# A change to a kernel

A Trainium2 kernel in raw Bass. Each change is traced through the code before it is run; then its result is given, and at the end why.

## The inputs

From the reference program:

~~~python
kernel_name = 'mk_gnn_resnorm_d4_gnn_r16_a76f2f'
~~~

The reference program's inputs, by name, type and shape:

~~~text
x: float32 [6250, 256]
src: int32 [100000]
dst: int32 [100000]
edge_attr_128: float32 [100000, 128]
edge_weight: float32 [100000]
L0_gnn_W: float32 [256, 256]
L0_gnn_b: float32 [256]
L1_gnn_W1: float32 [256, 256]
L1_gnn_b1: float32 [256]
L1_gnn_W2: float32 [256, 256]
L1_gnn_b2: float32 [256]
L1_gnn_eps: float32 []
L1_gnn_gamma: float32 [256]
L1_gnn_beta: float32 [256]
L2_gnn_eps: float32 [1]
L2_gnn_W1: float32 [256, 256]
L2_gnn_b1: float32 [256]
L2_gnn_g1: float32 [256]
L2_gnn_be1: float32 [256]
L2_gnn_W2: float32 [256, 256]
L2_gnn_b2: float32 [256]
L2_gnn_g2: float32 [256]
L2_gnn_be2: float32 [256]
L3_gnn_w_W: float32 [256, 256]
L3_gnn_w_b: float32 [256]
L3_gnn_ew_W: float32 [128, 256]
L3_gnn_ew_b: float32 [256]
L3_gnn_a_W: float32 [768, 1]
L3_gnn_a_b: float32 [1]
~~~

## The kernel

This version passes the check below. Parts that the changes do not touch are left out, as marked.

~~~python
from contextlib import ExitStack
import concourse.bass as bass
from concourse import mybir
P = 128
ALU = mybir.AluOpType
ACT = mybir.ActivationFunctionType
F32 = mybir.dt.float32
I32 = mybir.dt.int32
BF16 = mybir.dt.bfloat16
F32R = mybir.dt.float32r
U8 = mybir.dt.uint8
AX_X = mybir.AxisListType.X
N_NODES = 6250
N_EDGES = 100000
D = 256
D_EDGE = 128
KC = D // P
T = -(-N_NODES // P)
LAST = N_NODES - (T - 1) * P
NPAD = T * P
COLS = 784
EP = N_EDGES // COLS
TAIL = N_EDGES - EP * COLS
EVEN = EP // 16 * 16
SLOPE = 0.2
LN_EPS = 1e-5
BN_EPS = 1e-5
G = 8
RG = 4
R = G * RG
BIN = 16
FULL = BIN * P
SLOTS = T * BIN
SUMS = SLOTS + T
GROUPS = SLOTS // G
# ... lines 36 to 38 left out
ITERS = -(-MOST_SLOTS // R)
SLOTS3 = ITERS * R
GROUPS3 = SLOTS3 // G
RG3 = 5
R3 = G * RG3
HALF = G // 2
FRONT = P
# ... lines 46 to 50 left out
UC = 7
CH = SLOTS // UC
CB = T // UC
RS = 3
WS = 2 * D
RINGS = (RS, RS, RG, RG3)
# ... lines 57 to 76 left out
HW = D + 1
SB = 4
NB = -(-T // SB)
NJ = -(-T // 2)
JOB_LAG = 3
JOBS_INSIDE = ITERS - JOB_LAG
assert RG3 > JOB_LAG and ITERS % RG3 == 1 and ITERS > 2 * RG3
assert T % 2 and all((2 * j + 3) * BIN + 2 * j + 2 <= R * (j + JOB_LAG) for j in range(JOBS_INSIDE))
assert JOBS_INSIDE == ROUNDS - 1 == NJ - 2
# ... lines 86 to 91 stand in the diff
    if not isinstance(n, int) or n > 0:
        eng.wait_ge(sem, n)
def rounds(eng, n, body, first=True):
    if first:
        body(0)
# ... lines 97 to 105 left out
def staggered(eng, ahead, behind):
    def body(b, q, nt):
# ... lines 108 to 112 left out
def in_job(j):
    return 1 if isinstance(j, int) and j == NJ - 1 else 2
# ... lines 115 to 117 left out
def all_jobs(eng, body):
    body(0)
    with eng.Fori(1, NJ - 1) as j:
        body(j)
    body(NJ - 1)
# ... lines 123 to 127 left out
def group_of(r, k):
    return r * RG + (k + 2)
def bin_of(r, k):
    return r * 2 + (1 + k // 2)
def sums_until(layer, r, k):
    return r * (2 * BIN + 2) + (layer * SUMS + (BIN + 1) * (1 + k // 2) + (k % 2) * (G + 1))
# ... lines 134 to 141 stand in the diff
    return b, u * RG + k
def edge_rounds(eng, edge_round):
# ... lines 144 to 160 left out
def each_batch(body, first=0, end=NB):
    for b in range(first, end):
        body(b, b % 2, min(SB, T - b * SB))
def gnn_program(nc, a, out):
    with ExitStack() as ctx:
        def sb(name, shape, dt=F32):
            return ctx.enter_context(nc.sbuf_tensor(name, shape, dt))
        table = [nc.dram_tensor(f"table{i}", [NPAD, w], F32).ap() for i, w in enumerate((WS, WS, D, HW))]
        rec_src = nc.dram_tensor("rec_src", [LIST + SPARE, 4], F32).ap()
        rec_dst = nc.dram_tensor("rec_dst", [LIST + SPARE, 2], F32).ap()
        def two_names(name, shape):
            with nc.sbuf_tensor(name, shape, F32) as whole:
                pass
            return whole, sb(name + "_parts", shape, F32R)
        X = sb("X", [P, T, D])
        ACC = sb("ACC", [P, T * D])
        ZT, ZT_parts = two_names("ZT", [P, T * HW])
        meta_src = sb("meta_src", [P, SLOTS, 4])
# ... lines 179 to 186 stand in the diff
        donor = sb("donor", [P, 2, 52], U8)
        W = sb("W", [P, 2 * KC, D])
        bc = sb("bc", [P, 3, D])
        ewW = sb("ewW", [P, D])
        xT, xT_parts = two_names("xT", [P, 2, KC, SB * P])
        z1 = sb("z1", [P, SB * D])
        ident = sb("ident", [P, P])
        iota = sb("iota", [P, P])
        ones = sb("ones", [P, P])
        before = sb("before", [P, P])
# ... lines 197 to 200 left out
        small = sb("small", [P, 6, T])
# ... lines 202 to 218 left out
        acc3 = ACC[:, :].rearrange("p (t w) -> p t w", w=D)
# ... lines 220 to 265 left out
        slot_no = reset
# ... lines 267 to 274 left out
        cols = att[:, :, :].rearrange("p i g -> p (i g)")
        bins = corr[:, :, :].rearrange("p i g -> p (i g)")
# ... lines 277 to 282 left out
        unit_rows = [ZT[:, 0:(UC + 1) * P * f].rearrange("p (c e f) -> p c e f", e=P, f=f) for f in (4, 2)]
# ... lines 284 to 297 left out
        left = z1[:, D:3 * D].rearrange("p (i d) -> p i d", i=2)
        split_rows = flat_dst[:, 400:400 + 2 * WS].rearrange("p (i w) -> p i w", w=WS)
# ... lines 300 to 308 stand in the diff
        def norms(n):
            o = 160 + (2 * SB * 12 if n == 2 else 0)
            return cslot[:, o:o + 2 * SB * 12].rearrange("p (q j s) -> p q j s", q=2, j=SB)
# ... lines 312 to 325 left out
        def slot_sum(j):
            return ps[:, j // 2, (j % 2) * D:(j % 2 + 1) * D]
        def list_home(n, c):
            return (7 if c == UC else c), 0
        def list_3(c, i):
            n = min(P, SLOTS3 - c * P)
# ... lines 332 to 334 left out
        def att_bank(q):
# ... lines 336 to 350 stand in the diff
        sem = {n: ctx.enter_context(nc.semaphore(n)) for n in names.split()}
        gathered = [ctx.enter_context(nc.semaphore(f"gathered{i}")) for i in range(RG3)]
        scattered = [ctx.enter_context(nc.semaphore(f"scattered{i}")) for i in range(SG)]
        ln_var = [ctx.enter_context(nc.semaphore(f"ln_var{i}")) for i in range(5)]
        ln_ready = [ctx.enter_context(nc.semaphore(f"ln_ready{i}")) for i in range(5)]
# ... lines 356 to 361 stand in the diff
        WEIGHTS = [80, 160, 192, 256]
# ... lines 363 to 369 left out
        KEYS_IN = 6 * 16
# ... lines 371 to 377 stand in the diff
        def split_home(j):
            return split_last[j - (NJ - 2)] if isinstance(j, int) and j >= NJ - 2 else split_rows
        def ring_slots_3(e):
# ... lines 381 to 387 stand in the diff
            if isinstance(b, int):
                o = b * SB * HW + k * min(SB, T - b * SB) * P
                return ZT[:, o:o + n]
            return ZT[:, bass.ds(b * (SB * HW) + k * (SB * P), n)]
# ... lines 392 to 394 left out
        def own_tiles(eng, which, at, most=T - 1):
            _, found = nc.values_load_multi_w_load_instructions(
                tile_at[0:1, which, at], engines=(eng,), min_val=0, max_val=most,
                skip_runtime_bounds_check_because="a place holds one of T tiles")
# ... lines 399 to 401 left out
        def place(view, j, i):
            t = j * 2 + i
            one = slice(t, t + 1) if isinstance(t, int) else bass.ds(t, 1)
            return view[:, one, :].rearrange("p o d -> p (o d)")
        def pair(flat, j):
            return flat[:, 2 * j * D:(2 * j + in_job(j)) * D] if isinstance(j, int) else flat[:, bass.ds(j * (2 * D), 2 * D)]
# ... lines 408 to 416 left out
        def _(sp):
# ... lines 418 to 465 left out
                             split_rows[:, 0:n, :]).then_inc(sem["table_in"], 16)
            load_attr(0, 0, AR, 1)
            sp.wait_ge(sem["pool_set"], 1)
# ... lines 469 to 485 left out
            sp.wait_ge(sem["pay_set"], 8)
            whole = FRONT + EP * COLS
# ... lines 488 to 495 left out
            def store_parts(j):
                found = own_tiles(mybir.EngineType.SP, 0, places(j))
                sp.wait_ge(sem["parts_ready"], j + 1)
                for i, t in enumerate(found):
                    sp.dma_start(table[1][bass.ds(t * P, P), :], split_home(j)[:, i, :]).then_inc(sem["table_in"], 16)
            def store_x(layer, which):
                def body(j):
                    found = own_tiles(mybir.EngineType.SP, which, places(j))
# ... lines 504 to 520 stand in the diff
                found = own_tiles(mybir.EngineType.SP, 0, nodes_of(b, nt))
                wait(sp, sem["h_step"], b + 1)
                for j, t in enumerate(found):
                    at = b * SB + j
                    one = slice(at, at + 1) if isinstance(at, int) else bass.ds(at, 1)
                    sp.dma_start(table[3][bass.ds(t * P, P), :],
                                 ht[:, one, :].rearrange("p o w -> p (o w)")).then_inc(sem["table_in"], 16)
            batches(sp, store_h)
            def store_out(j):
                found = own_tiles(mybir.EngineType.SP, 0, places(j), T - 1 if in_job(j) == 1 else T - 2)
                sp.wait_ge(sem["rows_done"], j + (ROWS[3] + 1))
# ... lines 532 to 539 left out
        def _(pool):
            pool.memset(ones[:, :], 1.0).then_inc(sem["consts"], 1)
            pool.memset(ident[:, :], 0.0).then_inc(sem["consts"], 1)
            pool.memset(token[:, :], 0.0).then_inc(sem["consts"], 1)
            pool.iota(iota[:, :], [[1, P]], base=0, channel_multiplier=0,
                      allow_small_or_imprecise_dtypes=True).then_inc(sem["consts"], 1)
            pool.iota(slot_no[:, :], [[1, SLOTS3]], base=0, channel_multiplier=0,
                      allow_small_or_imprecise_dtypes=True).then_inc(sem["consts"], 1)
            pool.iota(lane_no[:, :], [[0, 1]], base=0, channel_multiplier=1,
                      allow_small_or_imprecise_dtypes=True).then_inc(sem["consts"], 1)
            pool.wait_ge(sem["consts"], 6)
# ... lines 551 to 559 left out
            pool.memset(X[:, T - 1, :], 0.0).then_inc(sem["pool_set"], 1)
            pool.memset(steps[:, :, :, 0], 0.0).then_inc(sem["pool_set"], 1)
# ... lines 562 to 564 left out
                                       ALU.is_equal).then_inc(sem["marked"], 1)
            pool.wait_ge(sem["bucket_ready"], 1)
# ... lines 567 to 596 left out
                        pool.wait_ge(sem["pay_set"], 3 if c == 0 else 6)
# ... lines 598 to 610 left out
                    pool.wait_ge(sem["summed"], last * G + G + (last * G + G) // BIN)
# ... lines 612 to 637 left out
            def gather(layer):
                width = HW if layer == 3 else D
                ids = meta[layer]
                pool.wait_ge(sem["table_in"], TABLE_IN[layer])
                wait(pool, sem["summed"], layer * SUMS)
                groups = RINGS[layer]
                depth = groups * G
                def slot(s):
                    if layer < 2:
                        return ring_parts[:, ring_place(layer, s // G) * G + s % G, :].bitcast(I32)
                    return (ring, ring_3)[layer - 2][:, s % depth, 0:width]
                rows = table[layer].bitcast(I32) if layer < 2 else table[layer]
                for s in range(SLOTS3 if layer == 3 else SLOTS):
                    if layer < 2 and s % CH == 0:
# ... lines 652 to 657 stand in the diff
                        pool.wait_ge(sem["h_step"], NB + (RING_TILE + s) // SB - OWN_FIRST_BATCH + 1)
# ... lines 659 to 664 stand in the diff
            pool.wait_ge(sem["fill_in"], FILL_IN)
            scatter_src(0, COLS)
# ... lines 667 to 674 left out
                pool.wait_ge(scattered[k], 16 * COLS // SG)
            fetch_list(0, rec_src)
# ... lines 677 to 682 stand in the diff
            gather(3)
        @block.scalar
        def _(act):
            def copy_pay(columns):
                for f, row in ((2, weight_row), (0, key[1]), (1, key[0])):
                    nc.scalar.copy(pay_src[:, columns, f], row[:, columns]).then_inc(sem["pay_set"], 1)
            def copy_list(f):
                nc.scalar.copy(pay_dst[:, :, f], key[f]).then_inc(sem["pay_set"], 1)
            def count_marks(b):
                act.wait_ge(sem["marked"], b - MARKED + 1)
                nc.scalar.activation(mask[:, b, :], mask[:, b, :], ACT.Copy,
                                     accum_out=small[:, 0, b:b + 1]).then_inc(sem["counted"], 1)
            def own_marks(b0, b1):
                for n in range(b0, b1):
                    nc.scalar.activation(below_out, bucket, ACT.Abs, scale=-1.0, bias=iota[:, n:n + 1]).then_inc(sem["act_may"], 1)
                    act.wait_ge(sem["act_may"], (n - MARKED_END) * 2 + 1)
                    nc.scalar.activation(mask[:, n, :], below_out, ACT.Relu, scale=-1.0, bias=ones[:, 0:1],
                                         accum_out=small[:, 0, n:n + 1]).then_inc(sem["act_may"], 1)
                    act.wait_ge(sem["act_may"], (n - MARKED_END) * 2 + 2)
# ... lines 702 to 713 left out
                ins.then_inc(sem["step_ready"], 1)
            act.wait_ge(sem["consts"], 6)
            act.wait_ge(sem["bucket_ready"], 1)
            own_marks(MARKED_END, MARKED_END + 3)
            act.wait_ge(sem["src_in"], SRC_IN)
# ... lines 719 to 724 left out
            act.wait_ge(sem["wT_psum"], 1)
            act.wait_ge(sem["weights_in"], WEIGHTS[0])
            nc.scalar.copy(W[:, KC:2 * KC, :], ps[:, 6, :].rearrange("p (k d) -> p k d", k=KC)).then_inc(sem["wT_ready"], 1)
# ... lines 728 to 735 left out
            act.wait_ge(sem["marked"], MARKED_END - MARKED + 1)
# ... lines 737 to 747 left out
                act.wait_ge(sem["xT_psum"], j + 1)
# ... lines 749 to 753 left out
                wait(act, sem["table_in"], j * 16)
# ... lines 755 to 775 left out
                            act.wait_ge(sem["bucket_ready"], 2)
# ... lines 777 to 788 left out
                act.wait_ge(sem["table_in"], TABLE_IN[0])
# ... lines 790 to 800 left out
                    act.sem_inc(sem["act_may"], 1)
# ... lines 802 to 804 left out
                    ins.then_inc(sem["rows_done"], 1)
                    if layer == 0:
                        act.wait_ge(sem["table_in"], j * (2 * 16) + TABLE_IN[0])
                        act.sem_inc(sem["act_may"], 1)
# ... lines 809 to 813 left out
                    act.wait_ge(sem["rows_done"], j + (ROWS[layer] + 1))
                    act.sem_inc(sem["act_may"], 1)
                    nc.scalar.activation(pair(ACC, j), ones[:, 0:1].to_broadcast([P, in_job(j) * D]), ACT.Copy,
                                         scale=0.0).then_inc(sem["acc_zeroed"], 1)
# ... lines 818 to 820 left out
                act.wait_ge(sem["xT_psum"], j + (XB[layer] + 1))
# ... lines 822 to 831 left out
            act.wait_ge(sem["tile_ready"], 2)
# ... lines 833 to 868 left out
                wait(act, sem["summed"], sums_until(2, r, k - 1))
# ... lines 870 to 877 left out
                act.sem_inc(sem["act_may"], 1)
# ... lines 879 to 896 left out
                act.sem_inc(sem["act_may"], 1)
# ... lines 898 to 924 left out
                act.sem_inc(sem["act_may"], 1)
# ... lines 926 to 931 left out
                ins.then_inc(sem["rows_done"], 1)
            def node_columns(b, q, nt):
                wait(act, sem["xT_psum"], b + (XB[3] + 1))
# ... lines 935 to 968 left out
                wait(act, sem["summed"], g * G + (3 * SUMS - G))
# ... lines 970 to 974 left out
                act.wait_ge(sem["scale_ready"], j + 1)
                act.sem_inc(sem["act_may"], 1)
# ... lines 977 to 979 left out
                ins.then_inc(sem["acc_scaled"], 1)
# ... lines 981 to 983 left out
                act.sem_inc(sem["act_may"], 1)
# ... lines 985 to 988 left out
                ins.then_inc(sem["rows_done"], 1)
# ... lines 990 to 1020 left out
        def _(pe):
# ... lines 1022 to 1033 left out
                nc.tensor.transpose(ps[0:T, 7, 200:200 + P], row_key, ident[:, :]).then_inc(sem["endT_psum"], 1)
                pe.wait_ge(sem["keys_compared"], n + 1)
                nc.tensor.matmul(ps[0:T, 7, 140:143], later, cols[0:T, 0:3], start=True, stop=True)
                nc.tensor.matmul(ps[0:T, 7, 143:145], giving, cols[0:T, 3:5], start=True, stop=True).then_inc(sem["start_psum"], 1)
                pe.wait_ge(sem["place_known"], n + 1)
                nc.tensor.matmul(ps[0:T, 7, 146:147], giving, cols[0:T, 20:21], start=True, stop=True).then_inc(sem["chain_psum"], 1)
                pe.wait_ge(sem["placed"], n + 1)
# ... lines 1041 to 1044 left out
                                 stop=True).then_inc(sem["place_psum"], 1)
# ... lines 1046 to 1059 left out
                pe.wait_ge(sem["offsets_3"], 1)
# ... lines 1061 to 1086 left out
            mm.then_inc(sem["wT_psum"], 1)
            pe.wait_ge(sem["wT_ready"], 1)
# ... lines 1089 to 1094 left out
                mm.then_inc(sem["xT_psum"], 1)
# ... lines 1096 to 1148 left out
            pe.wait_ge(sem["pool_set"], 1)
# ... lines 1150 to 1157 left out
            pe.wait_ge(sem["tables_ready"], 2)
# ... lines 1159 to 1161 left out
            def add_parts(o, chosen, parts):
                for i, part in enumerate(parts):
                    mm = nc.tensor.matmul(o, chosen, part, start=(i == 0), stop=(i == len(parts) - 1))
                return mm
            def slot_sums(layer, r, k):
                g, n = group_of(r, k), sums_until(layer, r, k)
                first = 1 if k % 2 == 0 else 0
                wait(pe, *ring_filled(layer, r, k))
                wait(pe, sem["sel_ready"], g + (layer * GROUPS + 1))
                if first:
                    wait(pe, sem["cross_ready"], bin_of(r, k) + (layer * T + 1))
                    wait(pe, sem["added"], n - BIN)
                    add_parts(cross_sum, sel_x_parts[:, :] if layer < 2 else sel_x[:, :], ring_slot(layer, r, k, 0)).then_inc(sem["summed"], 1)
                for j in range(G):
# ... lines 1176 to 1181 stand in the diff
                for j in range(G):
                    if j % HALF == 0:
                        wait(pe, sem["sel_ready"], g * 2 + (3 * GROUPS + 1 + j // HALF))
                    n = g * G + (3 * SUMS + j)
                    if j % 2 == 0:
                        wait(pe, sem["added"], n - G + min(2, G - j))
                    nc.tensor.matmul(slot_sum(j), sel[:, q, j, :], ring_3[:, ring_slots_3(e), 0:D][:, j, :],
                                     start=True, stop=True).then_inc(sem["summed"], 1)
# ... lines 1190 to 1197 left out
                wait(pe, sem["job_in"], JB[layer] + j + 1)
# ... lines 1199 to 1203 left out
                mm.then_inc(sem["xT_psum"], 1)
# ... lines 1205 to 1232 left out
                        pe.wait_ge(sem["bias_split"], 1)
# ... lines 1234 to 1268 left out
                pe.wait_ge(sem["past_ready"], 1)
# ... lines 1270 to 1293 left out
                pe.wait_ge(sem["rows_done"], b + (ROWS[2] + 1))
# ... lines 1295 to 1299 left out
                mm.then_inc(sem["xT_psum"], 1)
# ... lines 1301 to 1355 left out
        def _(dve):
            chain = {"dve_chain": 0, "branch_chain": 0}
            linked = ["dve_chain"]
            def link(ins):
                n = linked[0]
                chain[n] += 1
                ins.then_inc(sem[n], 1)
                dve.wait_ge(sem[n], chain[n])
# ... lines 1364 to 1368 left out
            dve.wait_ge(sem["consts"], 6)
# ... lines 1370 to 1376 left out
            dve.wait_ge(sem["src_in"], SRC_IN)
            def tile_row(n, which):
                link(v.tensor_scalar(ibuf, key[which], 7, None, ALU.arith_shift_right))
                v.tensor_copy(bucket, ibuf).then_inc(sem["bucket_ready"], 1)
                dve.wait_ge(sem["bucket_ready"], n + 1)
# ... lines 1382 to 1442 left out
            def order_tiles(n):
                order_rows(n)
                dve.wait_ge(sem["endT_psum"], n + 1)
# ... lines 1446 to 1453 left out
                v.tensor_scalar(later, row_key[0:T, :], col_of(KEY), None, ALU.is_gt).then_inc(sem["keys_compared"], 1)
# ... lines 1455 to 1528 left out
                mine, at = small[0:CH, 3, 0:UC], small[0:CH, 3, UC:2 * UC]
# ... lines 1530 to 1537 left out
                v.tensor_copy(unit_at[0:T, n * (UC + 1) + UC:(n + 1) * (UC + 1)], bins[0:T, 6:7]).then_inc(sem["units_known"], 1)
# ... lines 1539 to 1542 left out
                link(v.tensor_scalar(table_at[n][:, 0:25 * BIN], halves[0][0], float(P), None, ALU.mult))
                v.tensor_scalar(table_at[n][:, 25 * BIN:SLOTS], halves[1][0], float(P), None, ALU.mult).then_inc(sem["tables_ready"], 1)
                dve.wait_ge(sem["tables_ready"], n + 1)
            def bin_lanes():
                whole = cols[:, 38:39].bitcast(I32)
# ... lines 1548 to 1553 stand in the diff
            def order_slots_3():
                link(v.tensor_scalar(one_hot_3, slot_no[0:T, :], endT[0:T, 0, 0:1], None, ALU.is_ge))
                v.scalar_tensor_tensor(one_hot_3, slot_no[0:T, :], endT[0:T, 0, 1:2], one_hot_3, ALU.is_lt,
                                       ALU.mult).then_inc(sem["offsets_3"], 1)
                at = unit_at[:, 2 * (UC + 1):]
# ... lines 1559 to 1567 left out
            def take_list(n):
# ... lines 1569 to 1573 left out
                for c in range(UC):
                    dve.wait_ge(sem["list_psum"], n * (UC + 1) + c + 2)
                    bank, at = list_home(n, c)
                    found = ps[:, bank, at:at + fields * CH].rearrange("p (f s) -> p f s", f=fields)
                    slots = slice(c * CH, (c + 1) * CH)
# ... lines 1579 to 1582 left out
                    v.tensor_scalar(into[:, slots, 0].bitcast(I32), found[:, 0, :], float(N_NODES - 1), None, ALU.min)
                    if n == 0:
                        v.tensor_copy(into[:, slots, 2], found[:, 2, :])
                        v.tensor_copy(into[:, slots, 3], found[:, 3, :])
# ... lines 1587 to 1592 stand in the diff
                    slots = slice(c * P, c * P + n)
                    dve.wait_ge(sem["list_psum"], 2 * (UC + 1) + c + 1)
                    v.tensor_scalar(meta_dst[:, slots, 0].bitcast(I32), list_3(c, 0), float(N_NODES - 1), None, ALU.min)
# ... lines 1596 to 1601 stand in the diff
                h = SLOTS3 // 2
                for j in range(2):
                    ins = v.tensor_scalar(tile_src[:, j * h:(j + 1) * h], ps[:, 2 + j, 0:h], float(T - 1), float(D), ALU.min, ALU.mult)
                ins.then_inc(sem["tile_ready"], 1)
# ... lines 1606 to 1613 left out
            def rank_src(i, s):
                n = i * RB + s
                def step(k, ins):
                    ins.then_inc(sem["rank_step"], 1)
                    dve.wait_ge(sem["rank_step"], n * RSTEPS + k)
# ... lines 1619 to 1673 left out
            dve.wait_ge(sem["table_in"], TABLE_IN[0])
# ... lines 1675 to 1683 left out
                linked[0] = "dve_chain"
            order_tiles(1)
# ... lines 1686 to 1691 stand in the diff
                    wait(dve, sem["scaled"], g)
                else:
                    wait(dve, sem["summed"], sums_until(layer, r, k - 1))
                into, done = (other, "one_ready") if layer == 2 else (sel_parts[:, k % 2, :, :], "sel_ready")
                v.tensor_tensor(into, node_no.rearrange("p (o e) -> p o e", o=1).to_broadcast([P, G, P]),
                                m[:, bass.ds(g * G, G), 1:2].to_broadcast([P, G, P]), ALU.is_equal).then_inc(sem[done], 1)
# ... lines 1698 to 1706 left out
            def registers(tiles, at, n):
                _, found = nc.values_load_multi_w_load_instructions(
# ... lines 1709 to 1740 left out
            def aggregate_all(layer, during):
# ... lines 1742 to 1744 left out
                dve.wait_ge(sem["added"], (layer + 1) * SUMS)
            def norm_steps(name, per_batch):
                done = [0]
                def step(b, ins):
                    done[0] += 1
                    ins.then_inc(sem[name], 1)
                    wait(dve, sem[name], b * per_batch + ((done[0] - 1) % per_batch + 1))
# ... lines 1752 to 1788 stand in the diff
                for i, x in enumerate(rows):
                    ins = v.tensor_tensor(split_home(j)[:, i, D:WS], x, split_home(j)[:, i, 0:D], ALU.subtract)
                ins.then_inc(sem["parts_ready"], 1)
            def add_own(layer, which):
                def body(j):
                    rows = x_rows(own_tiles(mybir.EngineType.DVE, which, places(j)))
                    eps = col[:, EPS1 + layer - 1:EPS1 + layer]
                    for i, x in enumerate(rows):
                        ins = v.scalar_tensor_tensor(place(acc3, j, i), x, eps, place(acc3, j, i), ALU.mult, ALU.add)
                    ins.then_inc(sem["job_in"], 1)
                return body
            def sums_1(j):
                rows = x_rows(own_tiles(mybir.EngineType.DVE, 1, places(j)))
                mine = [place(acc3, j, i) for i in range(len(rows))]
                dve.wait_ge(sem["y_psum"], j + (YB[1] + 1))
                for i, x in enumerate(rows):
# ... lines 1805 to 1829 stand in the diff
                add_own(1, 1)(j)
            def second_quarter_1(j):
                if not isinstance(j, int) or j > 0:
                    scales_1(j - 1)
            def column_stats(j):
# ... lines 1835 to 1837 left out
                for m in range(KC):
                    at = stats[0][:, m, j, :] if isinstance(j, int) else \
                        stats[0][:, m, bass.ds(j, 1), :].rearrange("p o s -> p (o s)")
                    v.bn_stats(at, pair_column(j, m)[:, 0:n]).then_inc(sem["bn_in"], 1)
# ... lines 1842 to 1846 left out
            scales_0(NJ - 1)
# ... lines 1848 to 1853 stand in the diff
            link(v.tensor_copy(bias16[0:1, 0, :], b2_term[0:1, :]))
# ... lines 1855 to 1858 left out
            v.tensor_copy(bias16[64:65, 0, :], b2_left[64:65, :]).then_inc(sem["bias_split"], 1)
            dve.wait_ge(sem["acc_zeroed"], NJ)
# ... lines 1861 to 1878 left out
            for which, (g, be) in enumerate(((G1, BE1), (G2, BE2))):
# ... lines 1880 to 1889 left out
                dve.wait_ge(sem["bn_in"], (NJ + which * NB) * KC)
# ... lines 1891 to 1894 left out
                link(v.reciprocal(mv[:, :, 4], mv[:, :, 3]))
                link(v.tensor_tensor(mv[:, :, 5], mv[:, :, 4], col[:, g:g + 2], ALU.mult))
# ... lines 1897 to 1903 stand in the diff
                for j, x in enumerate(rows):
# ... lines 1905 to 1913 stand in the diff
                    t = b * SB + j
                    ins = v.scalar_tensor_tensor(out[:, j, :], tile_of(ht[:, :, 0:D], b, j), 1.0, bc[:, vector, :],
# ... lines 1916 to 2013 left out
            def weights_of(j):
                _, found = nc.values_load_multi_w_load_instructions(
                    end_at[0:1, places(j)], engines=(mybir.EngineType.DVE,), min_val=0,
                    max_val=SLOTS3, skip_runtime_bounds_check_because="a tile ends at a slot")
# ... lines 2018 to 2036 stand in the diff
                for k in range(RG):
# ... lines 2038 to 2082 left out
~~~

## The check

Each version is built for the chip and then run in the instruction-level simulator with its race detector on. The run must end, and the outputs must be finite and agree with the reference within bounds. A version can fail by a data race, a semaphore race, a deadlock, NaN or inf, wrong values, a read of memory that it has not written, or a refusal by the build. The simulator fills memory that was never written with NaN and refuses most reads of bytes that still belong to an earlier tile.

## Change 1, to the kernel above

~~~diff
--- before.py
+++ after.py
@@ -86,6 +86,17 @@
 assert EP == P - 1 and 0 < TAIL < COLS and TAIL % EC == 0 and SB * (NB - 1) + 1 == T and NB % 2 and DITERS * SC * SG == COLS
 assert COLS % RN == RN // 2 and ES % 2 == 0 and ES % AR == 0 and RB % 2 == 0
 assert NJ == SITERS
+ROW_BINS = [range(4, T - 2, 3), range(4, T - 2, 3), [4 + 5 * i // 2 for i in range(18)]]
+ROW_CHUNK = 32
+ROW_PARTS = P // ROW_CHUNK
+ROW_AHEAD = 10
+ROW_PACE = 9
+PARTS_AT = 92
+STORES_AT = 170
+def row_slot(b):
+    return b * BIN + 2 * (b // CB + 1)
+ROW_SLOTS = [[row_slot(b) for b in bins] for bins in ROW_BINS] + [[]]
+assert UC == BIN // 2 - 1 and all(s % BIN and s < SLOTS for slots in ROW_SLOTS for s in slots)
 RING_TILE = T - R3
 OWN_FIRST_BATCH = RING_TILE // SB
 def wait(eng, sem, n):
@@ -134,8 +145,12 @@
 def all_rounds_3(eng, body):
     for i in range(ITERS):
         body(i, i // RG3, i % RG3)
-def ring_uses(layer, n):
-    return sum(len(range(n, GROUPS, RINGS[i])) for i in range(layer) if n < RINGS[i])
+def gathers_in(layer, g):
+    return sum(s not in ROW_SLOTS[layer] for s in range(g * G, g * G + G))
+def gathers_until(layer, g):
+    n = g % RINGS[layer]
+    before = sum(gathers_in(i, h) for i in range(layer) if n < RINGS[i] for h in range(n, GROUPS, RINGS[i]))
+    return before + sum(gathers_in(layer, h) for h in range(n, g + 1, RINGS[layer]))
 def ring_place(layer, g):
     return (g + 1) % RS if layer < 2 else g % RG
 def ring_group_3(b, u, k):
@@ -179,8 +194,8 @@
         meta_dst = sb("meta_dst", [P, SLOTS3, 2])
         tile_src = sb("tile_src", [P, SUMS + 1], I32)
         tile_dst = sb("tile_dst", [P, SUMS + 1], I32)
-        reset = sb("reset", [P, SLOTS3])
-        cslot = sb("cslot", [P, SLOTS3])
+        reset, reset_parts = two_names("reset", [P, SLOTS3])
+        cslot, cslot_parts = two_names("cslot", [P, SLOTS3])
         sel_x, sel_x_parts = two_names("sel_x", [P, P])
         unit_at = sb("unit_at", [P, 2 * (UC + 1) + UC], I32)
         unit_tile = sb("unit_tile", [P, UC])
@@ -300,9 +315,20 @@
         attrT = xT[:, :, :, :].rearrange("p q k n -> p (q k) n")
         first_xT = z1[:, 0:2 * D].rearrange("p (k n) -> p k n", k=KC)
         meta = [meta_src, meta_dst, meta_src, meta_dst]
+        row_sum = [ewW[:, n * P:(n + 1) * P] for n in range(2)]
+        row_ids = [rows.bitcast(I32) for rows in row_sum]
         value_3 = tile_dst[:, 0:SLOTS3].bitcast(F32)
         bin_tile = [tile[:, 0:SUMS].rearrange("p (b i) -> p b i", i=BIN + 1) for tile in (tile_src, tile_dst)]
         table_at = [flat_dst[:, 400:400 + SUMS], z1[:, 128:128 + SUMS]]
+        def row_home(layer, q):
+            if layer < 2:
+                return (cslot_parts, reset_parts)[q][:, 0:4 * (P + 4)].rearrange("p (i d) -> p i d", i=4)[:, :, 0:P]
+            return ZT[:, q * (D + 1):(q + 1) * (D + 1)]
+        def row_operand(layer, q):
+            if layer < 2:
+                home = row_home(layer, q)
+                return [home[:, 0:2, :], home[:, 2:4, :]]
+            return [row_home(layer, q)[:, 0:D]]
         def job_norms(n):
             o = 24 if n == 2 else 0
             return ends[:, 1, :, :].rearrange("p i t -> p (i t)")[:, o:o + 24].rearrange("p (j s) -> p j s", j=2)
@@ -336,15 +362,15 @@
             return psf[:, (4 + 2 * q) * 512:(4 + 2 * q) * 512 + G * P]
         names = """units_known list_in list_psum listed cross_ready lanes_ready chain_psum
           bin_psum bins_ready offset_psum order_known branch_chain past_psum split_chain scat2_ready token2 edge_part split_ready w_ready weighed one_ready
-          keys_compared start_psum placed place_psum place_known offsets_3 src_in pool_set bucket_ready marked step_ready rank_step pay_set tables_ready bias_split job_in job_w job_step0 job_step3 acc_zeroed
+          keys_compared start_psum placed place_psum place_known offsets_3 src_in pool_set bucket_ready marked step_ready rank_step pay_set tables_ready bias_split job_in acc_zeroed
           scaled mask_part run_done prefix_out ew_psum lin_ready consts
           ident_ready zeroed keys_in x_in fill_in table_in stored weights_in
           cols_in dve_chain counted prefix record_ready ends_ready
-          endT_psum past_ready tile_ready wT_psum wT_ready xT_psum
+          row_known endT_psum past_ready tile_ready wT_psum wT_ready xT_psum
           xT_sbuf z_psum z_sbuf y_psum y_used attrT_psum attrT_sbuf ez_psum pay_ready
           sel_ready summed added eps_ready
           parts_hi parts_ready
-          ln_step2 ln_step3 job_step1a job_step1b job_step1c job_step0b job_step3b stats_may act_may rows_done scale_ready acc_scaled bn_in
+          stats_may act_may rows_done scale_ready acc_scaled bn_in
           bn_var bn_sqrt bn_scale bn_applied back_psum back_used s1_ready h_step h_relu c_psum
           c_ready ev_ready ne_ready mask_logit t_psum max_ready bias_ready
           corr_ready probT_ready p_psum"""
@@ -356,6 +382,7 @@
         ln_sqrt = [ctx.enter_context(nc.semaphore(f"ln_sqrt{i}")) for i in range(5)]
         fetched = [ctx.enter_context(nc.semaphore(f"fetched{i}")) for i in range(UC + 1)]
         scattered2 = [ctx.enter_context(nc.semaphore(f"scattered2_{i}")) for i in range(SG)]
+        rows_in = [[ctx.enter_context(nc.semaphore(f"rows_in{i}_{q}")) for q in range(2)] for i in range(3)]
         attr_in = [ctx.enter_context(nc.semaphore(f"attr_in{i}")) for i in range(AR)]
         TABLE_IN = [16 * (NJ + T * i) for i in range(4)]
         ROWS = [0, NJ, 2 * NJ, 2 * NJ + NB]
@@ -371,7 +398,12 @@
         FILL_IN = 4 * 16
         def ring_filled(layer, r, k):
             g, n = group_of(r, k), RINGS[layer]
-            return gathered[g % n], 16 * G * (ring_uses(layer, g % n) + g // n + 1)
+            return gathered[g % n], 16 * gathers_until(layer, g)
+        def rows_landed(layer, s):
+            at = ROW_SLOTS[layer].index(s)
+            return rows_in[layer][at % 2], 16 * P * (at // 2 + 1)
+        def row_slot_summed(layer, s):
+            return layer * SUMS + s + s // BIN + 2
         def ring_slot(layer, r, k, j):
             s = ring_place(layer, group_of(r, k)) * G + j
             return [ring_parts[:, s, 0:D], ring_parts[:, s, D:WS]] if layer < 2 else [ring[:, s, 0:D]]
@@ -381,7 +413,7 @@
             return slice(e % RG3 * G, (e % RG3 + 1) * G)
         def ring_filled_3(b, e):
             n = e % RG3
-            return gathered[n], b * (RG * 16 * G) + 16 * G * (ring_uses(3, n) + e // RG3 + 1)
+            return gathered[n], 16 * gathers_until(3, b * (RG3 * RG) + e)
         def tiles(view, b, nt):
             return view[:, b * SB:b * SB + nt] if isinstance(b, int) else view[:, bass.ds(b * SB, nt)]
         def zt(b, k, n):
@@ -504,17 +536,51 @@
                     sp.wait_ge(sem["rows_done"], j + (ROWS[layer - 1] + 1))
                     for t in found:
                         sp.dma_start(table[layer][bass.ds(t * P, P), :], X[:, bass.ds(t, 1), :].rearrange("p o d -> p (o d)")).then_inc(sem["table_in"], 16)
-                all_jobs(sp, body)
+                return body
             sp.wait_ge(sem["pay_ready"], ESTEPS)
             load_weights(a["L1_gnn_W1"], a["L1_gnn_W2"], (a["L1_gnn_b2"], a["L1_gnn_gamma"], a["L1_gnn_beta"]))
             sp.wait_ge(sem["tile_ready"], 2)
-            store_parts(0)
-            with sp.Fori(1, NJ - 2) as j:
-                store_parts(j)
-            store_parts(NJ - 2)
-            store_parts(NJ - 1)
-            store_x(2, 1)
+            def row_chunk(layer, at, part):
+                s, q = ROW_SLOTS[layer][at], at % 2
+                if part == 0 and at < 2:
+                    sp.wait_ge(sem["table_in"], TABLE_IN[layer])
+                    sp.wait_ge(sem["row_known"], layer + 1)
+                    if layer == 1:
+                        sp.wait_ge(sem["bias_split"], 1)
+                    if layer == 2:
+                        sp.wait_ge(sem["summed"], 2 * SUMS)
+                if part == 0 and at >= 2:
+                    sp.wait_ge(sem["summed"], row_slot_summed(layer, ROW_SLOTS[layer][at - 2]))
+                width = WS if layer < 2 else D
+                _, found = nc.values_load_multi_w_load_instructions(
+                    row_ids[layer % 2][s % CH:s % CH + 1, part * ROW_CHUNK:(part + 1) * ROW_CHUNK],
+                    engines=(mybir.EngineType.SP,), min_val=0, max_val=(N_NODES - 1) * width,
+                    skip_runtime_bounds_check_because="a list names one of N_NODES nodes")
+                flat = table[layer].rearrange("n d -> (n d)")
+                for i, first in enumerate(found):
+                    e = part * ROW_CHUNK + i
+                    if layer < 2:
+                        row = flat[bass.ds(first, WS)].rearrange("(a i d) -> a i d", a=1, i=4)
+                        sp.dma_start(row_home(layer, q)[e:e + 1, :, :].bitcast(F32), row).then_inc(rows_in[layer][q], 16)
+                    else:
+                        row = flat[bass.ds(first, D + 1)].rearrange("(a d) -> a d", a=1)
+                        sp.dma_start(row_home(layer, q)[e:e + 1, :], row).then_inc(rows_in[layer][q], 16)
+            def chunks_among(layer, store, first):
+                j = 0
+                for at, s in enumerate(ROW_SLOTS[layer]):
+                    for part in range(ROW_PARTS):
+                        begins = s - ROW_AHEAD - (ROW_PARTS - part) * ROW_PACE
+                        while store is not None and j < NJ and first + j * R <= begins:
+                            store(j)
+                            j += 1
+                        row_chunk(layer, at, part)
+                if store is not None:
+                    for j in range(j, NJ):
+                        store(j)
+            chunks_among(0, store_parts, PARTS_AT)
+            chunks_among(1, store_x(2, 1), STORES_AT)
             load_weights(a["L2_gnn_W1"], a["L2_gnn_W2"], ())
+            chunks_among(2, None, 0)
             sp.wait_ge(sem["z_psum"], ZB["2b"])
             load_weights(a["L3_gnn_w_W"], None, (a["L3_gnn_w_b"], aw[0:D], aw[D:2 * D]))
             def store_h(b, q, nt):
@@ -652,6 +718,7 @@
                         pool.wait_ge(sem["listed"], layer * UC + s // CH + 1)
                     if layer < 2 and s % G == 0 and s < depth and ring_place(layer, s // G) == 0:
                         pool.wait_ge(sem["list_psum"], (layer + 1) * (UC + 1))
+                        pool.wait_ge(sem["row_known"], layer + 1)
                     if layer == 3 and s == 0:
                         pool.wait_ge(sem["listed"], 3 * UC)
                     if layer == 3 and s < depth and (s == 0 or (RING_TILE + s) % SB == 0):
@@ -659,6 +726,8 @@
                     if s >= depth:
                         used = s - depth
                         pool.wait_ge(sem["summed"], layer * SUMS + (used + 1 if layer == 3 else used + used // BIN + 2))
+                    if s in ROW_SLOTS[layer]:
+                        continue
                     pool.indirect_dma_start(
                         slot(s), None, rows,
                         bass.IndirectOffsetOnAxis(ap=ids[:, s, 0:1].bitcast(I32), axis=0)).then_inc(gathered[s // G % groups], 16)
@@ -677,6 +746,9 @@
             gather(0)
             fetch_list(1, rec_dst)
             gather(1)
+            pool.wait_ge(sem["summed"], 2 * SUMS)
+            pool.iota(slot_no[:, :], [[1, SLOTS3]], base=0, channel_multiplier=0,
+                      allow_small_or_imprecise_dtypes=True).then_inc(sem["consts"], 1)
             gather(2)
             fetch_list_3()
             split_last_bias()
@@ -1176,6 +1248,12 @@
                     if j % 2 == 0:
                         wait(pe, sem["added"], n + j - (G - 2))
                     chosen = (sel_parts if layer < 2 else sel)[:, k % 2, j, :]
+                    if g * G + j in ROW_SLOTS[layer]:
+                        pe.wait_ge(*rows_landed(layer, g * G + j))
+                        q = ROW_SLOTS[layer].index(g * G + j) % 2
+                        o = slot_sum(j).rearrange("p (i d) -> p i d", i=2) if layer < 2 else slot_sum(j)
+                        add_parts(o, chosen, row_operand(layer, q)).then_inc(sem["summed"], 1)
+                        continue
                     add_parts(slot_sum(j), chosen, ring_slot(layer, r, k, j)).then_inc(sem["summed"], 1)
             def slot_sums_3(g, q, b, e):
                 wait(pe, *ring_filled_3(b, e))
@@ -1548,6 +1626,8 @@
                 link(v.tensor_copy(whole, lane_no[:, :]))
                 link(v.tensor_scalar(whole, whole, BIN - 1, None, ALU.bitwise_and))
                 link(v.tensor_copy(cols[:, 34:35], whole))
+                link(v.tensor_scalar(whole, whole, 1, None, ALU.arith_shift_right))
+                link(v.tensor_copy(cols[:, 39:40], whole))
                 link(v.tensor_scalar(cols[:, 35:36], cols[:, 34:35], 0.0, None, ALU.is_equal))
                 link(v.tensor_scalar(cols[:, 36:37], cols[:, 34:35], float(P), None, ALU.mult))
                 link(v.tensor_scalar(cols[:, 37:38], lane_no[:, :], float(P), None, ALU.mult))
@@ -1587,6 +1667,19 @@
                     v.tensor_tensor(into[:, slots, 1], found[:, 1, :], table_at[n][:, slots], ALU.subtract).then_inc(sem["listed"], 1)
                 dve.wait_ge(sem["listed"], (n + 1) * UC)
                 link(v.tensor_scalar(lane_x[n], into[:, 0:SLOTS:BIN, 1], -float(P), None, ALU.add))
+            def list_row_slots(n):
+                chosen = cols[0:CH, 0:UC]
+                if n == 0:
+                    link(v.tensor_scalar(chosen, iota[0:CH, 1:UC + 1], cols[0:CH, 39:40], None, ALU.is_equal))
+                mine = row_sum[n][0:CH, :]
+                for c in range(UC):
+                    names = unit_rows[n][0:CH, c, :, 0]
+                    link(v.tensor_scalar(mine, names, chosen[:, 0:1], None, ALU.mult) if c == 0 else
+                         v.scalar_tensor_tensor(mine, names, chosen[:, c:c + 1], mine, ALU.mult, ALU.add))
+                v.tensor_scalar(row_ids[n][0:CH, :], mine, float(N_NODES - 1), float(WS), ALU.min,
+                                ALU.mult).then_inc(sem["row_known"], 1)
+            def halve_row_slots():
+                v.tensor_scalar(row_ids[0][0:CH, :], row_ids[0][0:CH, :], D / WS, None, ALU.mult).then_inc(sem["row_known"], 1)
             def take_list_3():
                 for c in range(UC):
                     n = min(P, SLOTS3 - c * P)
@@ -1596,6 +1689,7 @@
                     v.tensor_copy(meta_dst[:, slots, 1], list_3(c, 1))
                     v.tensor_copy(value_3[:, slots], list_3(c, 2)).then_inc(sem["listed"], 1)
                 dve.wait_ge(sem["listed"], 3 * UC)
+                dve.wait_ge(sem["consts"], 7)
                 v.tensor_scalar(past_3, slot_no[0:T, :], endT[0:T, 0, 1:2], None, ALU.is_ge).then_inc(sem["past_ready"], 1)
             def slot_tiles_3():
                 dve.wait_ge(sem["past_psum"], 1)
@@ -1686,6 +1780,7 @@
             dve.wait_ge(sem["x_in"], 48)
             link(v.memset(ACC[:, :], 0.0))
             take_list(0)
+            list_row_slots(0)
             def select(layer, r, k):
                 g, m = group_of(r, k), meta[layer]
                 if layer == 2:
@@ -1752,37 +1847,34 @@
                 return step
             def pass_on():
                 dve.sem_inc(sem["stats_may"], 1)
-            def row_stats(n, step, b, s, rows):
+            def row_stats(n, b, s, rows):
                 pass_on()
                 for j, row in enumerate(rows):
                     ins = v.bn_stats(s[:, j, 0:6], row)
-                step(b, ins)
+                link(ins)
                 pass_on()
                 for j in range(len(rows)):
                     ins = v.bn_aggr(s[:, j, 6:8], s[:, j, 0:6])
-                step(b, ins)
+                link(ins)
                 nt = len(rows)
                 v.tensor_scalar(s[:, 0:nt, 8], s[:, 0:nt, 7], LN_EPS, None, ALU.add).then_inc(ln_var[n], 1)
-            def one_over(n, step, b, s, nt, free):
+            def one_over(n, b, s, nt, free):
                 wait(dve, ln_sqrt[n], b + 1)
                 wait(dve, sem["rows_done"], free)
-                step(b, v.reciprocal(s[:, 0:nt, 10], s[:, 0:nt, 9]))
+                link(v.reciprocal(s[:, 0:nt, 10], s[:, 0:nt, 9]))
                 v.scalar_tensor_tensor(s[:, 0:nt, 11], s[:, 0:nt, 6], -1.0, s[:, 0:nt, 10], ALU.mult, ALU.mult).then_inc(ln_ready[n], 1)
             def tile_of(view, b, j):
                 t = b * SB + j
                 one = slice(t, t + 1) if isinstance(t, int) else bass.ds(t, 1)
                 return view[:, one, :].rearrange("p o d -> p (o d)")
-            step0, step0b = norm_steps("job_step0", 3), norm_steps("job_step0b", 1)
-            step1a, step1b, step1c = norm_steps("job_step1a", 2), norm_steps("job_step1b", 6), norm_steps("job_step1c", 1)
-            step3, step3b = norm_steps("job_step3", 4), norm_steps("job_step3b", 1)
             def rows_0(j):
                 rows = x_rows(own_tiles(mybir.EngineType.DVE, 0, places(j)))
                 for i, x in enumerate(rows):
                     ins = v.tensor_tensor(place(acc3, j, i), place(acc3, j, i), x, ALU.add)
-                step0(j, ins)
-                row_stats(0, step0, j, job_norms(0), [place(acc3, j, i) for i in range(len(rows))])
+                link(ins)
+                row_stats(0, j, job_norms(0), [place(acc3, j, i) for i in range(len(rows))])
             def scales_0(j):
-                one_over(0, step0b, j, job_norms(0), in_job(j), j + ROWS[0])
+                one_over(0, j, job_norms(0), in_job(j), j + ROWS[0])
             def parts_0(j):
                 rows = x_rows(own_tiles(mybir.EngineType.DVE, 0, places(j)))
                 dve.wait_ge(sem["parts_hi"], j + (NJ + 1))
@@ -1805,25 +1897,25 @@
                     ins = v.tensor_tensor(mine[i], y_pair(j, i), x, ALU.add)
                 ins.then_inc(sem["y_used"], 1)
                 dve.wait_ge(sem["y_used"], j + (YB[1] + 1))
-                row_stats(1, step1a, j, job_norms(1), mine)
+                row_stats(1, j, job_norms(1), mine)
             def rows_1(j):
                 rows = x_rows(own_tiles(mybir.EngineType.DVE, 1, places(j)))
                 mine = [place(acc3, j, i) for i in range(len(rows))]
                 s = job_norms(1)
                 dve.wait_ge(ln_sqrt[1], j + 1)
-                step1b(j, v.reciprocal(s[:, 0:len(rows), 10], s[:, 0:len(rows), 9]))
+                link(v.reciprocal(s[:, 0:len(rows), 10], s[:, 0:len(rows), 9]))
                 for i, row in enumerate(mine):
                     ins = v.scalar_tensor_tensor(row, row, s[:, i, 6:7], bc[:, 1, :], ALU.subtract, ALU.mult)
-                step1b(j, ins)
+                link(ins)
                 for i, row in enumerate(mine):
                     ins = v.scalar_tensor_tensor(row, row, s[:, i, 10:11], bc[:, 2, :], ALU.mult, ALU.add)
-                step1b(j, ins)
+                link(ins)
                 for i, row in enumerate(mine):
                     ins = v.scalar_tensor_tensor(row, row, 0.0, rows[i], ALU.max, ALU.add)
-                step1b(j, ins)
-                row_stats(2, step1b, j, job_norms(2), mine)
+                link(ins)
+                row_stats(2, j, job_norms(2), mine)
             def scales_1(j):
-                one_over(2, step1c, j, job_norms(2), in_job(j), j + ROWS[1])
+                one_over(2, j, job_norms(2), in_job(j), j + ROWS[1])
             def first_quarter_1(j):
                 if not isinstance(j, int) or j > 0:
                     rows_1(j - 1)
@@ -1848,6 +1940,8 @@
             parts_0(NJ - 2)
             parts_0(NJ - 1)
             take_list(1)
+            list_row_slots(1)
+            halve_row_slots()
             dve.wait_ge(sem["weights_in"], WEIGHTS[1])
             link(v.memset(bias16[:, 0, :], 0.0))
             link(v.tensor_copy(b2_term, bc[:, 0, :]))
@@ -1897,7 +1991,6 @@
                 link(v.tensor_tensor(mv[:, :, 7], mv[:, :, 0], mv[:, :, 5], ALU.mult))
                 v.tensor_tensor(mv[:, :, 6], col[:, be:be + 2], mv[:, :, 7], ALU.subtract).then_inc(sem["bn_scale"], 1)
                 dve.wait_ge(sem["bn_scale"], which + 1)
-            back_step, back_last = norm_steps("ln_step2", 2), norm_steps("ln_step3", 1)
             def back(b, q, nt):
                 rows = x_rows(own_tiles(mybir.EngineType.DVE, 0, nodes_of(b, nt)))
                 wait(dve, sem["back_psum"], b + 1)
@@ -1905,9 +1998,9 @@
                     ins = v.tensor_tensor(tile_of(acc3, b, j), ps[:, 2 * q + j // 2, (j % 2) * D:(j % 2 + 1) * D], x, ALU.add)
                 ins.then_inc(sem["back_used"], 1)
                 wait(dve, sem["back_used"], b + 1)
-                row_stats(3, back_step, b, norms(3)[:, q], [tile_of(acc3, b, j) for j in range(nt)])
+                row_stats(3, b, norms(3)[:, q], [tile_of(acc3, b, j) for j in range(nt)])
             def rows_2(b, q, nt):
-                one_over(3, back_last, b, norms(3)[:, q], nt, b + (ROWS[2] - 1))
+                one_over(3, b, norms(3)[:, q], nt, b + (ROWS[2] - 1))
             h_step = norm_steps("h_step", 1)
             def products(b, nt, out, vector, total):
                 for j in range(nt):
@@ -2018,19 +2111,18 @@
                 wait(dve, sem["acc_scaled"], j)
                 for i, e in enumerate(found):
                     ins = v.tensor_copy(small[:, 2, i:i + 1], wsum[:, bass.ds(e, 1)])
-                weight_step(j, ins)
+                link(ins)
                 n = in_job(j)
-                weight_step(j, v.tensor_scalar(small[:, 0, 0:n], small[:, 2, 0:n], 1e-30, None, ALU.max))
+                link(v.tensor_scalar(small[:, 0, 0:n], small[:, 2, 0:n], 1e-30, None, ALU.max))
                 v.reciprocal(small[:, 1, 0:n], small[:, 0, 0:n]).then_inc(sem["scale_ready"], 1)
             def rows_3(j):
                 dve.wait_ge(sem["acc_scaled"], j + 1)
                 rows = pair(Xf, j)
-                step3(j, v.scalar_tensor_tensor(rows, rows, SLOPE, rows, ALU.mult, ALU.max))
-                step3(j, v.tensor_tensor(rows, rows, pair(ACC, j), ALU.add))
-                row_stats(4, step3, j, job_norms(4), [place(X, j, i) for i in range(in_job(j))])
+                link(v.scalar_tensor_tensor(rows, rows, SLOPE, rows, ALU.mult, ALU.max))
+                link(v.tensor_tensor(rows, rows, pair(ACC, j), ALU.add))
+                row_stats(4, j, job_norms(4), [place(X, j, i) for i in range(in_job(j))])
             def scales_3(j):
-                one_over(4, step3b, j, job_norms(4), in_job(j), j + ROWS[3])
-            weight_step = norm_steps("job_w", 2)
+                one_over(4, j, job_norms(4), in_job(j), j + ROWS[3])
             def attend_round(i, b, u):
                 last = isinstance(i, int) and i == ITERS - 1
                 inside = not isinstance(i, int) or i >= JOB_LAG
~~~

### Trace

1. Hunks in order.
- Constants: `ROW_BINS`, `row_slot`, `ROW_SLOTS`, pacing numbers.
- `ring_uses` becomes `gathers_in`/`gathers_until`.
- `reset` and `cslot` get F32R second names.
- `row_sum`/`row_ids` lie in `ewW`; `row_home`/`row_operand` lie in `cslot_parts`, `reset_parts`, or ZT columns 0..513.
- Semaphores: ten step names go; `row_known` and six `rows_in` come.
- `ring_filled`, `ring_filled_3`, `rows_landed`, `row_slot_summed`: wait values.
- SP: `row_chunk`, `chunks_among` replace the store loops.
- Pool: a `row_known` wait, a `continue` for row slots, a second iota of `slot_no`.
- PE: `slot_sums` takes row slots from the row homes.
- DVE: `cols[:, 39:40]`, `list_row_slots`, `halve_row_slots`, a `consts` wait of 7, and `link` in place of the step helpers.

2. Constants. T = 49, SLOTS = 784, SUMS = 833, CH = 112, CB = 7, NJ = 25. `range(4, 47, 3)` gives 15 bins, and the third list gives 18 (4, 6, 9, ..., 44, 46). Bin 4 gives slot 66, bin 7 gives 116, bin 46 gives 750. `s % BIN` is 2 to 14, never 0, so the assert holds. No row slot is a bin's first slot, which the cross sum reads from the ring.

3. Index lists. Slot s lies in unit c = s // 112 at lane s % 112, and s % 16 = 2(c+1). `chosen[p, c]` is 1 where (p & 15) >> 1 equals c+1, taken from `iota[.., 1:8]`. Slot 116 is unit 1, lane 4, 4 >> 1 = 2 = c+1. Slot 750 is unit 6, lane 78, 78 & 15 = 14, 14 >> 1 = 7. Both pick the right unit. The largest product is 6249 * 512, about 3.2 million, below 2^24, so fp32 is exact. The final op writes int32 over `mine` in place, after a `link`.

4. Who fills `unit_rows` before DVE reads it? `list_row_slots(n)` follows `take_list(n)`, which waits on `list_psum` for every unit; PE makes those from the fetched rows. Could Pool's gather overwrite them early? The list takes 8*128*4 = 4096 columns; one ring group takes 8*512 = 4096, so only ring place 0 coincides if the ring starts at ZT 0. Its first use now waits `row_known >= layer + 1`. Closed.

5. `row_known`: 1 after list 0, 2 after list 1, 3 after halving. `halve_row_slots` overwrites ids SP read in layer 0. Those loads preceded DMAs that PE waited for and summed, and DVE is past the layer's sums. `D / WS` is 0.5, exact.

6. Row homes, layers 0 and 1. ITERS = 26 follows from JOBS_INSIDE = 23, so SLOTS3 = 832 and 4*132 = 528 columns fit. The DMA moves [1, 4, 128] to [1, 4, 128], with the destination viewed as F32, so no cast arises; the Trainium skill says a float32r destination would need SWDGE. i = 0, 1 is the high part and 2, 3 the low part. Each operand is [128, 2, 128], 256 moving columns, written to half a PSUM bank through a view of the same shape. `add_parts` starts on the first and stops on the second, as for ring slots.

7. Does the F32 view matter to an F32R matmul? The gather uses `.bitcast(I32)` on both sides, and the new DMA uses F32. Whether the builder distinguishes these producers is not printed; the Trainium skill does not say. This stays a residual risk.

8. Row semaphore counts. `rows_landed` asks 16*128*(at//2+1): 2048 for at 0 and 1, 4096 for 2 and 3, and 18432 for the last of layer 2. SP begins `at` only after `row_slot_summed` of at-2, which is s + s//16 + 2: s+1 slots plus s//16+1 cross sums. For slot 66 that is 72. So no increment of the next load can fill an earlier wait, and the home is not overwritten while PE reads. Each DMA gives 16, and 128 give the whole row set.

9. Ring counts. `gathers_in` is 8, less the skipped slots. Pool's increments use `gathered[s // G % groups]`, the same residue as `gathers_until`. For layer 0, slot 66 is group 8, residue 2: groups 2, 5, 8 give 8+8+7 = 23, and PE waits 368. Later layers add every earlier use. Python ranges over g need integers; `gathered[g % n]` already indexed a list, and `all_rounds_3` passes integers. PE skips unfilled ring positions by the same list.

10. Deadlock on SP? Round r sums slots 32r+16 to 32r+47. The names suggest that job j runs in round j+1, ending near slot 32j+79; the schedule body is left out. Store j is put before a chunk only if 92+32j <= s-10-(4-part)*9, so s >= 32j+111. Thus store 0 precedes no chunk of a slot below 111. Store 22 (796) follows every chunk, since 750-19 = 731.

11. The reverse: ACT waits for store j-1 before reusing `split_rows`. Chunks before that store have s below 32j+106 and wait for a row slot about 96 earlier, near 32j+9, already due by then. In layer 1 the offset 170 leaves room for `rows_1(j - 1)` and the scales a quarter later. No cycle is found.

12. Layer change. The first chunks of the first two row slots of layer 1 wait `TABLE_IN[1]`, `row_known` 2 and `bias_split`. Every layer 0 store lies before, hence the layer's sums too. `bias_split` needs `WEIGHTS[1]`, loaded before the first chunk, so it can arrive.

13. Layer 2 homes in ZT. SP waits `summed` 2*SUMS, after the last `ring_parts` read if that ring lies in ZT. Where `ring` of layer 2 lies is left out. It needs 32 rows; columns 0..513 are the first two 257-wide tiles, and `ht` tiles begin there only for `h_step`, after layer 2. `D + 1` elements from row 6249 end inside the padded 6272 rows, written whole by the stores; only 0:D is used.

14. `slot_no` shares `reset`. Layer 0 and 1 rows overwrite it, and Pool rebuilds it after `summed` 2*SUMS. `take_list_3` waits `consts` 7, the seventh increment. `order_slots_3` also reads it; its call is left out, but PE's `offsets_3` wait stands among the ordering steps, so it likely belongs to the early phase. SP's `row_known` orders the overwrite after that.

15. `link` takes Python-counted waits, which hold only in unrolled code. The jobs ride on rounds whose PE side indexes lists with integers; `attend_round` has integer i. The loop driving `back` is left out, though `each_batch` is a Python loop. `link` puts the same self-wait after each op, and no other engine uses the removed names in printed lines. Semaphores fall by three.

16. `ewW` is reused for ids. Its edge-weight reads appear to end before `pay_ready`, and DVE reaches `list_row_slots(0)` behind later PE work; the lines are left out. The 32-value SP load is at most (N_NODES-1)*width, within the table.

17. Weighing. Counts, index selection and SP order all close; no certain fault shows. The riskiest new access is PE's read of a row home that SP refills, closed by `sp.wait_ge(sem["summed"], row_slot_summed(layer, ROW_SLOTS[layer][at - 2]))`. What remains open is the build's view of F32 DMAs into F32R operands, and hidden placements. The forecast is a pass.

Verdict before the run: it passes the check (chance of passing: 66 in 100).

### Result

The version passed the check. It also gave the right result on a Trainium2 chip.

## Why change 1 passed

A near version read memory that it had not written, or went out of bounds:

~~~text
RuntimeError: Attempt to read data for sbuf tensor cslot_parts (id: 17) accessed memory that's potentially conflicting with
  - cslot (line 187, 
~~~

From that version to this one:

~~~diff
--- before.py
+++ after.py
@@ -321,11 +321,11 @@
         bin_tile = [tile[:, 0:SUMS].rearrange("p (b i) -> p b i", i=BIN + 1) for tile in (tile_src, tile_dst)]
         table_at = [flat_dst[:, 400:400 + SUMS], z1[:, 128:128 + SUMS]]
-        def row_home(layer, q, whole=cslot, other_whole=reset):
+        def row_home(layer, q):
             if layer < 2:
-                return (whole, other_whole)[q][:, 0:4 * (P + 4)].rearrange("p (i d) -> p i d", i=4)[:, :, 0:P]
+                return (cslot_parts, reset_parts)[q][:, 0:4 * (P + 4)].rearrange("p (i d) -> p i d", i=4)[:, :, 0:P]
             return ZT[:, q * (D + 1):(q + 1) * (D + 1)]
         def row_operand(layer, q):
             if layer < 2:
-                home = row_home(layer, q, cslot_parts, reset_parts)
+                home = row_home(layer, q)
                 return [home[:, 0:2, :], home[:, 2:4, :]]
             return [row_home(layer, q)[:, 0:D]]
@@ -562,5 +562,5 @@
                     if layer < 2:
                         row = flat[bass.ds(first, WS)].rearrange("(a i d) -> a i d", a=1, i=4)
-                        sp.dma_start(row_home(layer, q)[e:e + 1, :, :], row).then_inc(rows_in[layer][q], 16)
+                        sp.dma_start(row_home(layer, q)[e:e + 1, :, :].bitcast(F32), row).then_inc(rows_in[layer][q], 16)
                     else:
                         row = flat[bass.ds(first, D + 1)].rearrange("(a d) -> a d", a=1)
~~~

The easiest place to break was the name under which the row homes are filled. `two_names` opens `whole`, lets it go, and allocates `name + "_parts"`, evidently on the same bytes, so `cslot` and `cslot_parts` are two tensors over one place. The near version's `row_home` defaulted to `cslot` and `reset`, so SP's DMA wrote the rows under the F32 names. `row_operand` gave PE the F32R names. Its message refuses a read of `cslot_parts` that may conflict with `cslot`; the reader is likely the `add_parts` matmul.

Here `row_home` returns `(cslot_parts, reset_parts)[q]` and the DMA writes `row_home(layer, q)[e:e + 1, :, :].bitcast(F32)`. Writer and reader share one tensor, and the F32 view avoids a cast to float32r, which the Trainium skill's page on DMA reserves for SWDGE.

The rule, from the statement of the check and the message, is that for most reads bytes are read under the name that last wrote them. The way back keeps it too: Pool rewrites `slot_no` (that is, `reset`) by iota, and `take_list_3` waits `dve.wait_ge(sem["consts"], 7)` before reading it. The near version was not run on a chip as far as shown; it addresses the same bytes.

The trace in hindsight. The forecast was right. Step 6 touched the deciding line, the DMA into an F32 view of `cslot_parts`, but only for the cast. Step 7 then left the matter open as a question of dtype; the printed `two_names` and the check's rule on another tile's bytes already pointed to tensor names, and the pass answers the question of dtype. Step 17 named PE's read of a row home that SP refills as the riskiest access; its ordering is sound, but the near version failed at such a read over the tensor name. The counts hold: 368, 72, 18432, 32j+111, 32j+106 and three fewer semaphores. Steps 10, 11, 13, 14, 15 and 16 rested partly on left-out lines or guesses; the pass settles those doubts for the simulator, and the chip run shows the right result.

To carry over. When a change puts new data into SBUF bytes that carry two tensor names, check that each writer uses the tensor its reader uses, and that a later return to the other name begins with a write under it.
